# A change to a kernel

A Trainium2 kernel in raw Bass. Each change is traced through the code before it is run; then its result is given, and at the end why.

## The inputs

From the reference program:

~~~python
kernel_name = 'mk_gnn_preln_d4_gnn_r8_22ed6f'
~~~

The reference program's inputs, by name, type and shape:

~~~text
x: float32 [6250, 64]
src: int32 [200000]
dst: int32 [200000]
edge_attr_16: float32 [200000, 16]
edge_attr_8: float32 [200000, 8]
edge_weight: float32 [200000]
L0_gnn_W: float32 [3, 64, 64]
L0_gnn_b: float32 [3, 64]
L1_gnn_W1: float32 [64, 80]
L1_gnn_W2: float32 [64, 64]
L1_gnn_att_l: float32 [64]
L1_gnn_att_r: float32 [64]
L1_gnn_bias: float32 [64]
L1_gnn_ln_gamma: float32 [64]
L1_gnn_ln_beta: float32 [64]
L2_gnn_W1: float32 [136, 64]
L2_gnn_b1: float32 [64]
L2_gnn_W2: float32 [64, 64]
L2_gnn_b2: float32 [64]
L3_gnn_W: float32 [64, 64]
L3_gnn_attn_l: float32 [64]
L3_gnn_attn_r: float32 [64]
L3_gnn_bias: float32 [64]
~~~

## The kernel

This version passes the check below. Parts that the changes do not touch are left out, as marked.

~~~python
import math
from contextlib import ExitStack
import numpy as np
import concourse.bass as bass
from concourse import mybir
F32 = mybir.dt.float32
I32 = mybir.dt.int32
BF16 = mybir.dt.bfloat16
ALU = mybir.AluOpType
ACT = mybir.ActivationFunctionType
AX = mybir.AxisListType
P = 128
N_NODES = 6250
N_EDGES = 200000
D = 64
LAYERS = 3
D16, D8 = 16, 8
T = -(-N_NODES // P)
TP = -(-T // 4) * 4
NB = T + 1
KC = -(-N_EDGES // (P * 32)) * 32
SLAB = 16
GE = 2 * P
BODY = 16
LAG = 8
CA = 4
BODY_A = 8
NGR = KC // 2
NCH = NGR // BODY
NG = -(-(-(-N_EDGES // GE) + T - 1) // BODY) * BODY
PLACED = [2, 3, 5, 9, 15, 15]
ACT_BINS = 28
NS = 2 * 1024
SCHED = 7
SCHED_A = 4
PAY = 32
NO_DST = 8192
W_AT, SRC_AT, DST_AT, E16_AT, E8_AT = 0, 1, 2, 3, 19
ROW = D + 1
NGA = KC // CA
NA = -(-(-(-N_EDGES // (CA * P)) + T - 1) // BODY_A) * BODY_A
ITER_A = NA // BODY_A
RING_A = 8
PEELED_A = 9
RING = 4
COLS = RING * 2 * BODY
# ... lines 47 to 53 stand in the diff
SLOTS = 8
TILES_A_STEP = 4
STEPS_N = TP // 4
PAD_TILES = TP - T
NO_SCORE = -2.0 ** 60
BIG = 2.0 ** 100
START = 2.0 ** 90
# ... lines 61 to 73 stand in the diff
C_MID = C_PAD + PAD_TILES
C_ROW = C_MID + NB
# ... lines 76 to 79 left out
def need(eng, sem, value):
    if isinstance(value, int) and value <= 0:
        return
    eng.wait_ge(sem, value)
class Own:
    def __init__(self, eng, sem):
        self.eng, self.sem, self.n = eng, sem, 0
    def wait(self):
        need(self.eng, self.sem, self.n)
    def count(self, instruction):
        instruction.then_inc(self.sem, 1)
        self.n = self.n + 1
def build(nc, d, out):
    with ExitStack() as ctx:
        def sb(name, shape, dt=F32):
            return ctx.enter_context(nc.sbuf_tensor(name, shape, dt))
# ... lines 96 to 103 stand in the diff
        UZ = area[:, UZ_START:Y_START].rearrange("p (h t c) -> p h t c", h=2, c=D)
# ... lines 105 to 112 stand in the diff
        GA = area[:, G_START:GA_END].rearrange("p (s c) -> p s c", c=ROW)
        GA_groups = area[:, G_START:GA_END].rearrange("p (g s c) -> p g s c", s=CA, c=ROW)
        ACC = sb("ACC", [P, TP, ROW])
        small = {n: sb("n_" + n, [P, TP]) for n in
                 ("arg", "res", "r", "q", "a", "b", "c", "e", "er", "s")}
        args3, res3 = sb("args3", [P, 3, TP]), sb("res3", [P, 3, TP])
        sums_of = ACC[:, :, :].rearrange("p t c -> p (t c)")[:, 0:TP * D].rearrange("p (t c) -> p t c", c=D)
        W = sb("W", [P, 2 * NG])
        DL = sb("DL", [P, 2 * NG])
# ... lines 122 to 127 stand in the diff
        z_flat = Z[:, :, :].rearrange("p t c -> p (t c)")
        pack_at = TP * D - 2 * PIECE * PAY
        pack_buf = [z_flat[:, pack_at + h * PIECE * PAY:pack_at + (h + 1) * PIECE * PAY].rearrange("p (s c) -> p s c", c=PAY)
                    for h in range(2)]
        table_parts = UZ[:, :, :, :].rearrange("p h t c -> p (h t c)").bitcast(BF16)[:, 0:TP * 3 * D].rearrange(
            "p (t k c) -> p t k c", k=3, c=D)
# ... lines 134 to 140 stand in the diff
                                                       ("ends", "starts", "extra", "has", "floors", "first_grp"))
        cum_a = sb("cum_a", [P, NB])
        grp_i = sb("grp_i", [P, 3, NB], I32)
        TI = area[:, 0:NG]
        TIA = sb("TIA", [P, NA])
# ... lines 146 to 154 stand in the diff
        ident, tri = const[:, C_ID:C_ID + P], const[:, C_TRI:C_TRI + P]
        iota, ones = const[:, C_IOTA:C_IOTA + P], const[:, C_ONE:C_ONE + P]
        bins, groups = const[:, C_BIN:C_BIN + NB], const[:, C_GRP:C_GRP + SCHED]
# ... lines 158 to 197 left out
        RES = sb("RES", [P, LAG + NA + BODY_A])
# ... lines 199 to 250 left out
        packed = nc.dram_tensor("packed", (P, NS, PAY), F32).ap()
        e8_items = nc.dram_tensor("e8_items", (P, NG * 2 * D8), F32).ap()
        packed_rows = packed.rearrange("p s c -> (p s) c")
# ... lines 254 to 267 stand in the diff
        sched_made, sched_stored, sched_loaded = sem("sched_made"), sem("sched_stored"), sem("sched_loaded")
        pos_made = sem("pos_made")
# ... lines 270 to 272 left out
        unpacked = sem("unpacked")
# ... lines 274 to 278 left out
        table_made, table_stored = sem("table_made"), sem("table_stored")
# ... lines 280 to 297 left out
        GCN, ATT, MLP = "gcn", "att", "mlp"
# ... lines 299 to 302 left out
        ITEMS_BEFORE = [sum(n_items(m) for m in range(n)) for n in range(PASSES)]
# ... lines 304 to 311 left out
        def steps(eng, body, lag, on_chip=False):
            for u in range(BODY):
                body(u, 0, on_chip)
            if on_chip:
                with nc.Fori(1, NCH, engines=[eng.engine], hint_back_edge=True) as i:
                    body(None, i, True)
            with nc.Fori(NCH if on_chip else 1, ITER, engines=[eng.engine], hint_back_edge=True) as i:
# ... lines 319 to 325 stand in the diff
                for u in range(BODY_A):
                    body(u, first)
            with nc.Fori(2, ITER_A, engines=[eng.engine], hint_back_edge=True) as i:
# ... lines 329 to 331 left out
        class Tiles:
            def __init__(self, words, bits):
                self.words, self.bits = words, bits
            def __getitem__(self, at):
                return self.words[at] >> self.bits
        class Slots:
            def __init__(self, words):
                self.words = words
            def __getitem__(self, at):
                return self.words[at] & 63
        loads = [0]
        def values(eng, what, n, top):
            loads[0] += 1
# ... lines 345 to 352 stand in the diff
            if u % 4 == 2 or (u == 0 and isinstance(i, int)):
                eng.wait_ge(rows_here, (quad[(u + 2) // 4 if u else 0] & 1023) + (ROWS_BEFORE[n] + 1))
        def ds(start, size):
            return slice(start, start + size) if isinstance(start, int) else bass.ds(start, size)
        block = ctx.enter_context(nc.Block())
        @block.sync
        def _(sp):
            sp.dma_start(const[:, :], d["constants"]).then_inc(s_const, 16)
            sp.dma_start(dst_raw, d["dst"]).then_inc(s_dst, 16)
# ... lines 362 to 366 left out
            for h in range(2):
# ... lines 368 to 375 left out
                for k in range(h * D8, P, 2 * D8):
                    small_loads.append((we_f[k:k + D8, h, :], d["w2_1"][2 * D:2 * D + D8, :]))
            sp.wait_ge(cleared, 1)
            for to, what in small_loads:
                sp.dma_start(to, what).then_inc(s_w, 16)
# ... lines 381 to 390 stand in the diff
            sp.wait_ge(pos_made, 1)
            for h in range(2):
                sp.dma_start(slab[:, h, :, :], d["payload"][:, h * SLAB:(h + 1) * SLAB, :]).then_inc(slab_in[h], 16)
                sp.dma_start(slab_pos[:, h, :], pos[:, h * SLAB:(h + 1) * SLAB]).then_inc(slab_in[h], 16)
            for j in range(len(PLACED)):
                sp.wait_ge(pos_made, j + 1)
                with sp.Fori(max(sum(PLACED[:j]), 1), sum(PLACED[:j + 1])) as i:
                    for h in range(2):
                        sp.wait_ge(scattered[h], i * (16 * SLAB))
                        at = i * (2 * SLAB) + h * SLAB
                        sp.dma_start(slab[:, h, :, :], d["payload"][:, bass.ds(at, SLAB), :]).then_inc(slab_in[h], 16)
                        sp.dma_start(slab_pos[:, h, :], pos[:, bass.ds(at, SLAB)]).then_inc(slab_in[h], 16)
# ... lines 403 to 412 stand in the diff
                        end = min(BODY // 2 * (h + 1), fetched(n))
                        for q in range(BODY // 2 * h, end):
                            sp.wait_ge(gathered[LANDS[n]][q], i * 32 + (landed(n) + 32))
                            if PLAN[n][0] != ATT or q % 2 == 1:
                                sp.sem_inc(rows_here, 1)
                        if not last:
                            indices(i + 1, h)
                    for q in range(fetched(n), BODY):
                        if PLAN[n][0] == GCN:
                            sp.wait_ge(taken[q - fetched(n)], i + (n * NCH + 1))
                        else:
                            sp.wait_ge(taken_e, i + 1)
                        sp.sem_inc(rows_here, 1)
# ... lines 426 to 430 left out
            sp.wait_ge(out_made, 1)
            full = N_NODES // P
            sp.dma_start(out[0:full * P, :].rearrange("(t p) c -> p t c", p=P), X[:, 0:full, :]).then_inc(out_stored, 16)
            sp.dma_start(out[full * P:N_NODES, :], X[0:N_NODES - full * P, full, :]).then_inc(out_stored, 16)
            sp.wait_ge(out_stored, 32)
        @block.gpsimd
        def _(pool):
# ... lines 438 to 445 left out
            for n, (kind, kb) in enumerate(PLAN):
                used, before_n, each, late = {GCN: (agg_ready, ITEMS_BEFORE[n], 1, 0), ATT: (zr_ready, kb, 1, 0),
                                              MLP: (h_done, kb, 3, 2)}[kind]
                pool.wait_ge(table_stored, 16 * (n + 1))
                def gathers(i, slot):
                    for h in range(2):
                        pool.wait_ge(idx_ready[h], i * 16 + 16 * (n * NCH + 1))
# ... lines 453 to 476 left out
        def _(v):
# ... lines 478 to 491 left out
            def reduce64(to, what):
                own.wait()
                own.count(v.tensor_reduce(to, what, AX.X, ALU.add))
            def tt(to, a, b, op):
                own.wait()
                own.count(v.tensor_tensor(to, a, b, op))
# ... lines 498 to 509 left out
                own.count(v.memset(w, 0.0))
            own.wait()
# ... lines 512 to 519 stand in the diff
            v.wait_ge(s_dst, 16)
            own.count(v.tensor_scalar(pos_hi, dst_raw, 7, None, ALU.logical_shift_right))
            own.wait()
            v.tensor_scalar(bucket, pos_hi, float(T), None, ALU.min).then_inc(bucket_made, 1)
            v.wait_ge(bucket_made, 1)
            low = NB - ACT_BINS
            at0 = own.n
# ... lines 527 to 562 left out
            def item_words(ks, cum_of, bits, top, to):
                n_j = ks.shape[-1]
                by_tile = [P, n_j, T]
                before = before_flat[:, 0:n_j * T].rearrange("p (j t) -> p j t", t=T)
                f0, f1 = sched_f[:, 0, 0:n_j], sched_f[:, 1, 0:n_j]
                tt(before, cum_of[:, 0:T].unsqueeze(1).to_broadcast(by_tile), ks.unsqueeze(2).to_broadcast(by_tile), ALU.is_le)
                reduce64(f0, before)
                tt(before, before, extra[:, 0:T].unsqueeze(1).to_broadcast(by_tile), ALU.mult)
                reduce64(f1, before)
                tt(f1, ks, f1, ALU.subtract)
                ts(f1, f1, float(top), None, ALU.min)
                own.wait()
                own.count(v.scalar_tensor_tensor(to, f0, float(1 << bits), f1, ALU.mult, ALU.add))
# ... lines 576 to 590 stand in the diff
                c0, c1 = c1, c1 + units * 2 * SLAB
                here = slice(c0, c1)
                ps_mask, ps_scan = bank[3][:, 0:c1 - c0], bank[4][:, 0:c1 - c0]
                at0 = own.n
                with v.Fori(0, NB) as b:
# ... lines 596 to 619 left out
            at0 = own.n
            first, items_a = RES[:, LAG:LAG + NA], gid[:, 0:NA]
# ... lines 622 to 654 left out
            v.tensor_copy(ve[:, :], ps_x[1][:, 8:8 + D16]).then_inc(unpacked, 1)
            v.wait_ge(unpacked, 1)
# ... lines 657 to 691 left out
            def product_starts():
                own.wait()
                v.tensor_copy(small["res"][:, 0:1], small["r"][:, 0:1]).then_inc(mm_src, 1)
# ... lines 695 to 716 left out
            def run_pass(n):
# ... lines 718 to 727 left out
                def one_hot(g, u, q):
                    need(v, agg_ready, g + (gb - 7))
                    v.tensor_tensor(OHB[:, q, :, :], iota_b[:, :].unsqueeze(1).to_broadcast([P, 2, P]),
                                    DLw[:, 2 * u:2 * u + 2].unsqueeze(2).to_broadcast([P, 2, P]),
                                    ALU.is_equal).then_inc(oh_ready, 1)
# ... lines 733 to 743 stand in the diff
                    if u == 0:
                        v.wait_ge(code_ready, i + (n * (NCH + 1) + 1))
                    for tile in range(u * TILES_A_STEP, min((u + 1) * TILES_A_STEP, T)):
                        need(v, tile_used, j + max(tile - SLOTS + 1, 0))
                        v.tensor_scalar(tile_hot(tile), code, float(tile), None, ALU.is_equal).then_inc(tile_ready, 1)
                def take_rows(i):
                    v.wait_ge(tile_used, i * T + (n * NCH * T + T))
# ... lines 751 to 757 left out
                def choose_e(i):
                    need(v, code_spread_e, i)
                    at = i * (2 * BODY) + (2 * BODY - ON_CHIP_E)
                    move(chosen_e, SRC[:, ds(at, ON_CHIP_E)]).then_inc(chosen_ready_e, 1)
                def tile_hots_e(i, u):
# ... lines 763 to 765 left out
                    for tile in here:
                        need(v, tile_used_e, i * T + max(tile - RING_E + 1, 0))
                        v.tensor_scalar(tile_hot_e(tile), code_e, float(tile), None, ALU.is_equal).then_inc(tile_ready_e, 1)
# ... lines 769 to 774 left out
                def hidden(g, r, col):
# ... lines 776 to 778 left out
                    v.tensor_tensor(H[:, r, :, :], ps_e[r % 2][:, 0:2 * D].rearrange("p (s c) -> p s c", s=2),
                                    G_groups[:, bass.ds(col, 1), :, 0:D].rearrange("p a s c -> p (a s) c"), ALU.add).then_inc(h_done, 1)
# ... lines 781 to 797 left out
                def add_up(g, r, t):
# ... lines 799 to 805 left out
                    v.tensor_tensor(acc, acc, ps_a[r % 2][:, 0:ROW], ALU.add).then_inc(acc_done, 1)
                lag = {GCN: 1, MLP: 7}[kind]
                def step(u, i, t, cols, quad, on_chip):
# ... lines 809 to 813 left out
                    if kind == MLP:
                        first = hidden(g - 4, (u - 4) % 4, cols[u - 4 + LAG]) if live(4) else iter(())
# ... lines 816 to 831 left out
                        if on_chip and u == 13:
                            take_rows_e(i)
                        return
                    if on_chip:
                        tile_hots(i, u)
# ... lines 837 to 843 stand in the diff
                        add_up(g - lag, (u - lag) % 8, t[u - lag + LAG])
                def split_attributes(i):
                    need(v, el_ready, i * BODY + eb)
                    v.wait_ge(e8_in, i * 16 + 16)
                    raw = EB[:, :, :]
                    three = [P, BODY, 3, 2 * D8]
                    first, second, last = E8P[:, :, 0:6:2, :], E8P[:, :, 1:6:2, :], E8P[:, :, 6:8, :]
                    e0 = i * 4 + 1
                    v.tensor_copy(first, raw.unsqueeze(2).to_broadcast(three)).then_inc(split_done, 1)
# ... lines 853 to 855 left out
                    v.tensor_copy(second, e8_rest[:, :, :].unsqueeze(2).to_broadcast(three)).then_inc(split_done, 1)
# ... lines 857 to 861 left out
                def windows(i):
# ... lines 863 to 866 left out
                    if not last:
                        if kind == MLP:
                            split_attributes(i)
                        move(DLw[:, :], DL[:, bass.ds(i * (2 * BODY), 2 * BODY)]).then_inc(win_done, 1)
                    v.wait_ge(win_done, i + (WINDOWS[n] + (0 if last else 1)))
                def body(u, i, on_chip):
# ... lines 873 to 886 stand in the diff
                if n > 0:
                    if n != 1:
                        steps(v, body, lag, on_chip=True)
                        v.wait_ge(acc_done, gb + NG)
# ... lines 891 to 895 left out
                    at0 = own.n
                    for lo, hi, on_chip in ((1, NCH, True), (NCH, ITER, False)):
# ... lines 898 to 901 left out
                        at0 = at0 + UNPACK_A_OPS[0] * (hi - lo)
                        own.n = at0
                    for u in range(lag):
                        body(u, ITER, False)
                    v.wait_ge(acc_done, gb + NG)
                    v.wait_ge(unpacked, 2 * (ITER + ITER_A) + 1)
# ... lines 908 to 924 stand in the diff
                v.wait_ge(acc_done, gb + NG)
                v.wait_ge(unpacked, 2 * ITER + 1)
                own.wait()
            def att_pass(n):
                kb, gb, eb = PLAN[n][1], ITEMS_BEFORE[n], SHARED[n]
                slope = SLOPES[n]
                sr = small_ring
                own_score = EAV if n == 3 else MASK
                def own_scores(g, u, r, words):
                    need(v, v_ready, g * 2 + (2 * kb - 14))
                    if u % 4 == 0:
                        v.wait_ge(rows_here, (words[u + 3 + LAG] & 511) + (ROWS_BEFORE[n] + 1))
                    scores = GA_groups[:, bass.ds(words[u + LAG] & 63, 1), :, D].rearrange("p a s -> p (a s)")
                    v.tensor_tensor(EL[:, r, :], scores, own_score[:, ds(g * CA, CA)], ALU.add).then_inc(el_ready, 1)
# ... lines 939 to 947 left out
                def node_score(g, r, t):
                    need(v, of_edge, g + (kb - 7))
                    move(pair[:, r, 0:1], small["er"][:, bass.ds(t, 1)]).then_inc(b_done, 1)
# ... lines 951 to 959 left out
                def shift(g, r, u):
                    last, first = pair[:, (r - 1) % 8, 1:2], RESw[:, u + LAG:u + LAG + 1]
# ... lines 962 to 980 left out
                def weigh(g, r, slot):
                    v.wait_ge(p_ready, g + (kb + 1))
                    got = GA_groups[:, bass.ds(slot, 1), :, 0:D].rearrange("p a s c -> p (a s) c")
                    v.tensor_tensor(ZR_A[:, r % 2, :, 0:D], got,
                                    ZR_A[:, r % 2, :, D].unsqueeze(2).to_broadcast([P, CA, D]), ALU.mult).then_inc(zr_ready, 1)
# ... lines 986 to 992 left out
                def windows(i):
                    last = isinstance(i, int) and i == ITER_A
                    need(v, oh_ready, i * BODY_A + gb)
                    if not last:
                        move(DLw[:, :], DLA[:, ds(i * (CA * BODY_A), CA * BODY_A)]).then_inc(win_done, 1)
                    need(v, shift_ready, i * BODY_A + (kb - 2) if not isinstance(i, int) or i > 0 else kb)
                    move(RESw[:, :], RES[:, ds(i * BODY_A, BODY_A + LAG)]).then_inc(win_done, 1)
# ... lines 1000 to 1024 left out
                def body(u, i):
                    for u in range(BODY_A) if u is None else [u]:
                        if u == 0:
                            windows(i)
                            body.words = values(v, sched_a[0:1, ds(i * BODY_A, BODY_A + LAG)], BODY_A + LAG, T * 512 + 511)
                        step(u, i, body.words)
                clear_sums()
                steps_a(v, body, 5)
                v.wait_ge(acc_done, gb + NA)
                v.wait_ge(rows_here, ROWS_BEFORE[n + 1])
            def three_parts(parts, what, rest):
                own.wait()
                own.count(v.tensor_copy(parts[0], what))
                tt(rest, what, parts[0], ALU.subtract)
                own.wait()
# ... lines 1040 to 1046 stand in the diff
            layer_input()
            q_, r_, a_, b_, c_, e_, s_ = (nodes(small[k]) for k in ("q", "r", "a", "b", "c", "e", "s"))
# ... lines 1049 to 1112 left out
            reduce64(args3[:, 2, :], Z[:, :, :])
            own.wait()
            ask(v.tensor_scalar(nodes(A), args3[:, 2, :], 1e-30, None, ALU.max))
            own.count(v.tensor_copy(a_, nodes(R)))
# ... lines 1117 to 1123 stand in the diff
                    buf = pack_buf[h]
                    half = BODY // 2
                    v.wait_ge(pack_in[h], j * (16 * half) + 16 * half)
                    v.wait_ge(unpacked, j * 2 + (h + 1))
                    at = ds((j * 2 + h) * PIECE, PIECE)
# ... lines 1129 to 1144 stand in the diff
                for h in range(2):
                    buf = pack_buf[h]
                    half = BODY_A // 2
                    v.wait_ge(pack_in[h], j * (16 * half) + (16 * half + 8 * BODY * ITER))
                    v.wait_ge(unpacked, j * 2 + (2 * ITER + h + 1))
                    at = ds((j * 2 + h) * PIECE, PIECE)
                    tile_of = TIA[:, ds((j * 2 + h) * half, half)].unsqueeze(2).to_broadcast([P, half, CA])
# ... lines 1152 to 1154 left out
                    local = DLA[:, at].rearrange("p (g s) -> p g s", s=CA)
                    own.count(v.scalar_tensor_tensor(local, tile_of, -float(P), local, ALU.mult, ALU.add))
                    reduce64(EAV[:, at], prod16[:, :, :])
                    own.count(v.tensor_scalar(MASK[:, at], DLA[:, at], 0.0, None, ALU.is_lt))
                    stt(MASK[:, at], DLA[:, at], float(P - 1), MASK[:, at], ALU.is_gt, ALU.add)
                    ts(MASK[:, at], MASK[:, at], NO_SCORE, None, ALU.mult)
                    own.wait()
                    v.tensor_tensor(EAV[:, at], EAV[:, at], MASK[:, at], ALU.add).then_inc(unpacked, 1)
# ... lines 1163 to 1170 stand in the diff
            for layer in range(LAYERS):
                if layer:
                    product_ends()
                    reduce64(args3[:, 2, :], U[:, :, :])
# ... lines 1175 to 1179 left out
                    tt(r_, res3[:, 1, :], s_, ALU.mult)
                    own.count(v.tensor_copy(a_, res3[:, 2, :]))
# ... lines 1182 to 1193 stand in the diff
                tt(Z[:, :, :], sums_of, sums_of, ALU.mult)
                reduce64(args3[:, 0, :], Z[:, :, :])
                if layer + 1 < LAYERS:
                    stt(Z[:, :, :], sums_of, 0.0, sums_of, ALU.max, ALU.mult)
# ... lines 1198 to 1225 left out
            def attention(n):
# ... lines 1227 to 1232 left out
                v.memset(Y[:, T:TP, D:ROW], NO_SCORE).then_inc(table_made, 1)
# ... lines 1234 to 1250 left out
            v.tensor_copy(small["c"][:, 0:1], small["r"][:, 0:1]).then_inc(table_made, 1)
# ... lines 1252 to 1268 left out
        def _(a):
# ... lines 1270 to 1335 left out
                def body(u, i):
                    for u in range(BODY_A) if u is None else [u]:
                        if not isinstance(i, int) or 0 <= BODY_A * i + u - 1 < NA:
                            matrices(i * BODY_A + (u - 1), (u - 1) % 4, (u - 1) % 8)
                        if not isinstance(i, int) or 0 <= BODY_A * i + u - 3 < NA:
                            weights(i * BODY_A + (u - 3), (u - 3) % 8)
                steps_a(a, body, 3)
            def mlp_pass(n):
# ... lines 1344 to 1366 left out
                def load_e8(i):
                    need(a, split_done, i * 4)
                    a.dma_start(EB[:, :, :].rearrange("p g c -> p (g c)"),
                                e8_items[:, ds(i * (BODY * 2 * D8), BODY * 2 * D8)]).then_inc(e8_in, 16)
                def body(u, i, on_chip, last=False):
                    if u is None or u == 0:
                        body.quad = quads_of(a, i)
                    for u in range(BODY) if u is None else [u]:
                        if not isinstance(i, int) or 0 <= BODY * i + u - 1 < NG:
                            if u > 0:
                                need_rows(a, n, body.quad, u - 1, i)
                            transposed(i * BODY + (u - 1), (u - 1) % 8)
                        if u == 1 and not last:
                            load_e8(i + 1)
                        if on_chip:
                            if u < BODY - 1:
                                tiles(i, u + 1)
                            if u == BODY - 2:
                                codes(i + 1)
                            if u == BODY - 1:
                                tiles(i + 1, 0)
                a.wait_ge(quads_made, 1)
                for h in range(2):
                    a.wait_ge(e8_out[h], 16 * ITER)
# ... lines 1391 to 1402 left out
            def code_made(n, i):
                a.wait_ge(code_spread, i + (n * (NCH + 1) + 1))
                need(a, tile_ready, i * T + n * NCH * T)
                a.activation(code, ps_code[:, 0:ON_CHIP * P], ACT.Identity, bias=own_row).then_inc(code_ready, 1)
# ... lines 1407 to 1410 left out
            def second_pass():
                half = BODY_A // 2
                def fetch(j):
                    group = values(a, sched_a[0:1, ds(j * BODY_A + LAG, BODY_A)], BODY_A, T * 512 + 511)
                    for h in range(2):
                        a.wait_ge(unpacked, j * 2 + (2 * ITER + h))
                        for k in range(half):
                            a.dma_start(pack_buf[h][:, CA * k:CA * k + CA, :],
                                        packed_groups_a[:, bass.ds(group[h * half + k] & 511, 1), :, :].rearrange(
                                            "p a s c -> p (a s) c")).then_inc(pack_in[h], 16)
                a.wait_ge(table_made, 2)
# ... lines 1422 to 1426 left out
                with a.Fori(1, NCH) as i:
                    fetch(i + 4)
                    code_made(1, i + 1)
                for j in range(NCH + 4, ITER_A):
                    fetch(j)
# ... lines 1432 to 1438 stand in the diff
                        for k in range(half):
                            a.dma_start(pack_buf[h][:, 2 * k:2 * k + 2, :],
                                        packed_groups[:, bass.ds(group[h * half + k] & 1023, 1), :, :].rearrange("p a s c -> p (a s) c")).then_inc(pack_in[h], 16)
                def store_e8(j):
                    for h in range(2):
                        a.wait_ge(pack_in[h], j * (16 * half) + 16 * half)
# ... lines 1445 to 1486 stand in the diff
                b = NB - ACT_BINS - 1 + j
                need(a, signs_summed, j - 1)
# ... lines 1489 to 1494 left out
            for layer in range(LAYERS):
# ... lines 1496 to 1508 left out
                else:
                    a.wait_ge(sched_loaded, 32)
# ... lines 1511 to 1522 left out
        def _(pe):
# ... lines 1524 to 1557 left out
            def gcn_pass(n):
                def spread(i):
                    pe.wait_ge(chosen_ready, i + (n * (NCH + 1) + 1))
# ... lines 1561 to 1565 left out
                def rows_from_table(i, u):
# ... lines 1567 to 1569 left out
                    for tile in range(u * TILES_A_STEP, min((u + 1) * TILES_A_STEP, T)):
                        pe.wait_ge(tile_ready, i * T + (n * NCH * T + tile + 1))
                        for c in range(ON_CHIP):
                            o = pe.matmul(ps_rows[c // 2][:, c % 2 * 3 * D:(c % 2 + 1) * 3 * D],
                                          tile_hot(tile)[:, c * P:(c + 1) * P],
                                          table_parts[:, tile, :, :].rearrange("p k c -> p (k c)"),
                                          start=tile == 0 and c % 2 == 0, stop=tile == T - 1 and c % 2 == 1)
                        o.then_inc(tile_used, 1)
# ... lines 1578 to 1584 stand in the diff
                            rows_from_table(i, u)
                        if on_chip and u == 13:
                            spread(i + 1)
                        pe.wait_ge(oh_ready, g + (ITEMS_BEFORE[n] + 1))
                        sums(g, u % 8, u % 2, n, [G_groups[:, bass.ds(body.cols[u], 1), c, 0:D].rearrange("p a c -> p (a c)")
                                                  for c in range(2)], D)
                steps(pe, body, 0, on_chip=True)
# ... lines 1592 to 1603 stand in the diff
                pe.wait_ge(oh_ready, g + (ITEMS_BEFORE[n] + 1))
# ... lines 1605 to 1636 left out
                def body(u, i):
                    for u in range(BODY_A) if u is None else [u]:
                        def live(back):
                            return not isinstance(i, int) or 0 <= BODY_A * i + u - back < NA
                        g = i * BODY_A + u
                        if live(1):
                            transposes_a(g - 1, (u - 1) % 4, (u - 1) % 8)
                        if live(4):
                            sums_a(g - 4, (u - 4) % 4, (u - 4) % 8)
                        if live(1):
                            matrix(g - 1, (u - 1) % 8)
                        if live(2):
                            to_edges(g - 2, (u - 2) % 8)
# ... lines 1650 to 1710 left out
            pe.wait_ge(sched_loaded, 32)
# ... lines 1712 to 1777 left out
~~~

## The check

Each version is built for the chip and then run in the instruction-level simulator with its race detector on. The run must end, and the outputs must be finite and agree with the reference within bounds. A version can fail by a data race, a semaphore race, a deadlock, NaN or inf, wrong values, a read of memory that it has not written, or a refusal by the build. The simulator fills memory that was never written with NaN and refuses most reads of bytes that still belong to an earlier tile.

## Change 1, to the kernel above

~~~diff
--- before.py
+++ after.py
@@ -47,7 +47,7 @@
 ITER = NG // BODY
 PASSES = 6
 PIECE = BODY
-AHEAD = 5
+AHEAD = 2
 ON_CHIP = 4
 ON_CHIP_E = 2
 RING_E = 7
@@ -61,13 +61,13 @@
 MAX_NORM = 1.0 - 0.004
 ATANH_MAX = math.atanh(MAX_NORM)
 LN_EPS = 1e-5
-assert 7 * KC <= CA * NA + 2 * NG + BODY * 2 * D8 + COLS * ROW and RING_A * 2 * BODY * ROW <= COLS * ROW + 2 * TP * D + TP * ROW
+assert RING_A * 2 * BODY * ROW <= COLS * ROW + 2 * TP * D + TP * ROW
 assert STEPS_N % 2 == 1 and KC % (2 * BODY) == 0 and NCH % RING == 1
 assert NCH * BODY_A == NGA and (NCH - PEELED_A) % RING_A == 0 and NA - NGA <= RING_A * BODY_A - 2 * BODY_A
 assert P * SCHED_A >= NA + BODY_A and NGA < 512 and ITER_A == NCH + 6
 assert NG - NGR <= RING * BODY - BODY and NG - NGR >= T - 1
 assert max(PLACED) * 2 * SLAB <= 512 and sum(PLACED) * 2 * SLAB == KC and KC % (2 * SLAB) == 0
-assert NS * P >= N_EDGES and P * SCHED >= NG + BODY and P * SCHED >= NGR + 2 * BODY
+assert NS * P >= N_EDGES and P * SCHED >= NG + BODY and NCH == ITER - 3
 C_ID, C_TRI, C_IOTA, C_ONE, C_BIN, C_GRP = 0, P, 2 * P, 3 * P, 4 * P, 4 * P + NB
 C_GRP_A = C_GRP + SCHED
 C_PAD = C_GRP_A + SCHED_A
@@ -96,8 +96,9 @@
         def sem(name):
             return ctx.enter_context(nc.semaphore(name))
         X = sb("X", [P, TP, D])
-        MASK_END, SRCI_END = CA * NA, CA * NA + 2 * NG
-        G_START = SRCI_END + BODY * 2 * D8
+        MASK_END = CA * NA
+        EB_END = MASK_END + BODY * 2 * D8
+        G_START = max(EB_END, 7 * KC - COLS * ROW)
         UZ_START = G_START + COLS * ROW
         Y_START = UZ_START + 2 * TP * D
         area = sb("area", [P, Y_START + TP * ROW])
@@ -105,8 +106,7 @@
         U, Z = UZ[:, 0, :, :], UZ[:, 1, :, :]
         Y = area[:, Y_START:].rearrange("p (t c) -> p t c", c=ROW)
         MASK = area[:, 0:MASK_END]
-        SRCI = area[:, MASK_END:SRCI_END].bitcast(I32)
-        EB = area[:, SRCI_END:G_START].rearrange("p (g c) -> p g c", c=2 * D8)
+        EB = area[:, MASK_END:EB_END].rearrange("p (g c) -> p g c", c=2 * D8)
         G = area[:, G_START:UZ_START].rearrange("p (s c) -> p s c", c=ROW)
         G_groups = area[:, G_START:UZ_START].rearrange("p (g s c) -> p g s c", s=2, c=ROW)
         GA_END = G_START + RING_A * 2 * BODY * ROW
@@ -122,6 +122,7 @@
         SRC = sb("SRC", [P, KC + 2 * BODY], I32)
         EAV = sb("EAV", [P, CA * NA])
         DLA = sb("DLA", [P, CA * NA])
+        group_rows = DLA[:, 0:2 * BODY * PAY].rearrange("p (s c) -> p s c", c=PAY)
         bucket, mask, signs, rank, dst_raw, pos, pos_hi = (area[:, i * KC:(i + 1) * KC] for i in range(7))
         signs = signs.bitcast(BF16).rearrange("p (h c) -> p h c", h=2)
         dst_raw, pos, pos_hi = (w.bitcast(I32) for w in (dst_raw, pos, pos_hi))
@@ -134,7 +135,7 @@
         y_flat = Y[:, :, :].rearrange("p t c -> p (t c)")
         slab = y_flat[:, 0:2 * SLAB * PAY].rearrange("p (h s c) -> p h s c", h=2, c=PAY)
         slab_pos = sb("slab_pos", [P, 2, SLAB], I32)
-        itmp = sb("itmp", [P, 2, PIECE], I32)
+        itmp = sb("itmp", [P, 2, 2 * BODY], I32)
         prod16 = sb("prod16", [P, PIECE, D16])
         cnt, base, tot, grp, cum = (sb(n, [P, NB]) for n in ("cnt", "base", "tot", "grp", "cum"))
         ends, starts, extra, has, floors, first_grp = (sb(n, [P, NB]) for n in
@@ -146,9 +147,9 @@
         sums = sb("sums", [P, NB])
         before_flat = U[:, :, :].rearrange("p t c -> p (t c)")
         sched_f = sb("sched_f", [P, 2, SCHED])
-        sched_i = sb("sched_i", [P, 2, SCHED], I32)
+        sched_i = sb("sched_i", [P, SCHED], I32)
         sched_ai = sb("sched_ai", [P, SCHED_A], I32)
-        sched = sb("sched", [1, 2, P * SCHED + LAG], I32)
+        sched = sb("sched", [1, P * SCHED + LAG], I32)
         sched_a = sb("sched_a", [1, P * SCHED_A + LAG], I32)
         quads = sb("quads", [1, P * SCHED // 4], I32)
         const = sb("const", [P, C_ALL])
@@ -254,14 +255,14 @@
         packed_groups = packed.rearrange("p (g s) c -> p g s c", s=2)
         packed_groups_a = packed.rearrange("p (g s) c -> p g s c", s=CA)
         table = nc.dram_tensor("table", (P * TP, ROW), F32).ap()
-        sched_d = nc.dram_tensor("sched_d", (2 * P * SCHED,), I32).ap()
+        sched_d = nc.dram_tensor("sched_d", (P * SCHED,), I32).ap()
         sched_ad = nc.dram_tensor("sched_ad", (P * SCHED_A,), I32).ap()
         s_const, s_w, s_x, s_dst = sem("s_const"), sem("s_w"), sem("s_x"), sem("s_dst")
         first_rows = sem("first_rows")
         s_gid, win_done = sem("s_gid"), sem("win_done")
         cleared, quads_made = sem("cleared"), sem("quads_made")
         e8_out = [sem("e8_out0"), sem("e8_out1")]
-        e8_in, src_in, rows_here = sem("e8_in"), sem("src_in"), sem("rows_here")
+        e8_in, group_in, src_made, rows_here = sem("e8_in"), sem("group_in"), sem("src_made"), sem("rows_here")
         dve_done = sem("dve_done")
         counted, prefixes = sem("counted"), sem("prefixes")
         bucket_made, signs_summed = sem("bucket_made"), sem("signs_summed")
@@ -319,7 +320,6 @@
                 body(None, i, False)
             for u in range(lag):
                 body(u, ITER, False)
-        WORD_OF, FIRST_OF = range(2)
         TOP = T * 1024 + 1023
         def steps_a(eng, body, lag):
             for first in range(2):
@@ -345,8 +345,8 @@
             regs = [eng.alloc_register(f"v{loads[0]}_{j}") for j in range(n)]
             eng.load(regs, what)
             return [eng.snap(r, donate=True, min_val=0, max_val=top) for r in regs]
-        def items_of(eng, row, i, back, top):
-            return values(eng, sched[0:1, row, ds(i * BODY + (LAG - back), BODY + back)], BODY + back, top)
+        def items_of(eng, i, back, top):
+            return values(eng, sched[0:1, ds(i * BODY + (LAG - back), BODY + back)], BODY + back, top)
         def quads_of(eng, i):
             return values(eng, quads[0:1, ds(i * (BODY // 4), BODY // 4 + 1)], BODY // 4 + 1, NGR - 1)
         def need_rows(eng, n, quad, u, i):
@@ -381,10 +381,9 @@
             sp.dma_start(gid, d["group_ids"]).then_inc(s_gid, 16)
             sp.dma_start(X[:, 0:T, :], d["x"]).then_inc(s_x, 16)
             sp.wait_ge(sched_made, 2)
-            sp.dma_start(sched_d.rearrange("(r p j) -> p r j", p=P, j=SCHED), sched_i[:, :, :]).then_inc(sched_stored, 16)
+            sp.dma_start(sched_d.rearrange("(p j) -> p j", p=P), sched_i[:, :]).then_inc(sched_stored, 16)
             sp.wait_ge(sched_stored, 16)
-            sp.dma_start(sched[0:1, :, LAG:LAG + P * SCHED],
-                         sched_d.rearrange("(a r n) -> a r n", a=1, r=2)).then_inc(sched_loaded, 16)
+            sp.dma_start(sched[0:1, LAG:LAG + P * SCHED], sched_d.rearrange("(a n) -> a n", a=1)).then_inc(sched_loaded, 16)
             sp.dma_start(sched_ad.rearrange("(p j) -> p j", p=P), sched_ai[:, :]).then_inc(sched_stored, 16)
             sp.wait_ge(sched_stored, 32)
             sp.dma_start(sched_a[0:1, LAG:LAG + P * SCHED_A], sched_ad.rearrange("(a n) -> a n", a=1)).then_inc(sched_loaded, 16)
@@ -403,10 +402,10 @@
             for n in range(PASSES):
                 sp.wait_ge(table_made, n + 1)
                 sp.dma_start(table.rearrange("(p t) c -> p (t c)", p=P),
-                             Y[:, :, :].rearrange("p t c -> p (t c)")).then_inc(table_stored, 16)
+                             (Y if n else ACC)[:, :, :].rearrange("p t c -> p (t c)")).then_inc(table_stored, 16)
                 def indices(i, h):
                     if n == 0:
-                        sp.wait_ge(src_in, i * (16 * BODY) + 16 * BODY)
+                        sp.wait_ge(src_made, i + 1)
                     sp.dma_start(idx[:, h, :], SRC[:, ds(i * (2 * BODY) + BODY * h, BODY)]).then_inc(idx_ready[h], 16)
                 def rows_of(i, last):
                     for h in range(2):
@@ -512,8 +511,9 @@
             v.memset(we_f, 0.0).then_inc(cleared, 1)
             v.wait_ge(s_const, 16)
             own.count(v.memset(X[:, T:TP, :], 0.0))
-            own.count(v.memset(sched[:, :, :], 0))
+            own.count(v.memset(sched[:, :], 0))
             own.count(v.memset(sched_a[:, :], 0))
+            own.count(v.memset(SRC[:, KC:], 0))
             own.count(v.memset(rank, 0.0))
             own.count(v.tensor_copy(iota_b[:, :], iota))
             own.count(v.tensor_copy(ident_b[:, :], ident))
@@ -576,15 +576,9 @@
             item_counts(9, cum_a)
             item_words(groups_a, cum_a, 9, NGA - 1, sched_ai[:, :])
             item_counts(8, cum)
-            item_words(groups, cum, 10, NGR - 1, sched_i[:, WORD_OF, :])
-            by_tile = [P, SCHED, T]
-            before = before_flat[:, 0:SCHED * T].rearrange("p (j t) -> p j t", t=T)
-            tt(before, floors[:, 0:T].unsqueeze(1).to_broadcast(by_tile), groups.unsqueeze(2).to_broadcast(by_tile), ALU.is_lt)
-            tt(before, before, extra[:, 0:T].unsqueeze(1).to_broadcast(by_tile), ALU.mult)
-            reduce64(sched_f[:, 0, :], before)
-            tt(sched_f[:, 0, :], groups, sched_f[:, 0, :], ALU.add)
-            own.wait()
-            v.tensor_scalar(sched_i[:, FIRST_OF, :], sched_f[:, 0, :], float(NG - 1), 2.0, ALU.min, ALU.mult).then_inc(sched_made, 1)
+            item_words(groups, cum, 10, NGR - 1, sched_i[:, :])
+            own.wait()
+            v.tensor_copy(grp[:, 0:1], floors[:, 0:1]).then_inc(sched_made, 1)
             v.memset(itmp[:, :, :], 0).then_inc(sched_made, 1)
             c1 = 0
             for units in PLACED:
@@ -733,11 +727,11 @@
                 def attributes(g, u, r):
                     need(v, mt_ready, g + (eb - 7))
                     move(E8S[:, r, :], e8_flat[:, u, :]).then_inc(el_ready, 1)
-                def choose(i):
+                def choose(i, made=None):
                     need(v, code_spread, i + n * (NCH + 1))
                     at = i * (2 * BODY) + (2 * BODY - ON_CHIP)
                     if n == 0:
-                        v.wait_ge(src_in, i * (16 * BODY) + 16 * BODY)
+                        v.wait_ge(src_made, made)
                     move(chosen[:, :], SRC[:, ds(at, ON_CHIP)]).then_inc(chosen_ready, 1)
                 def tile_hots(i, u):
                     j = i * T + n * NCH * T
@@ -837,7 +831,7 @@
                     if live(0):
                         weighted_one_hot(g, u, i, u % 8, quad)
                     if on_chip and u == 10:
-                        choose(i + 1)
+                        choose(i + 1, body.made(i))
                     if on_chip and u == 13:
                         take_rows(i)
                     if live(lag):
@@ -873,14 +867,15 @@
                     for u in range(BODY) if u is None else [u]:
                         if u == 0:
                             windows(i)
-                            words = items_of(v, WORD_OF, i, LAG, TOP)
+                            words = items_of(v, i, LAG, TOP)
                             body.t, body.cols = Tiles(words, 10), Slots(words)
                             if kind != MLP:
                                 body.quad = quads_of(v, i)
                         step(u, i, body.t, body.cols, body.quad, on_chip)
                 body.quad = None
+                body.made = lambda i: i + 2
                 if kind == GCN:
-                    choose(0)
+                    choose(0, 1)
                 if kind == MLP:
                     choose_e(0)
                 clear_sums()
@@ -908,17 +903,26 @@
                     own.wait()
                     return
                 unpack(AHEAD)
+                sources(AHEAD)
                 for u in range(BODY):
                     body(u, 0, True)
+                ops = UNPACK_OPS + SOURCE_OPS
                 at0 = own.n
-                with v.Fori(1, ITER - AHEAD) as i:
-                    own.n = (i - 1) * UNPACK_OPS + at0
+                with v.Fori(1, NCH - AHEAD) as i:
+                    own.n = (i - 1) * ops + at0
                     unpack(i + AHEAD)
+                    sources(i + AHEAD)
                     body(None, i, True)
-                own.n = at0 + UNPACK_OPS * (ITER - AHEAD - 1)
-                with v.Fori(ITER - AHEAD, NCH) as i:
-                    body(None, i, True)
-                with v.Fori(NCH, ITER) as i:
+                at0 = at0 + ops * (NCH - AHEAD - 1)
+                body.made = lambda i: NCH
+                for lo, hi, on_chip in ((NCH - AHEAD, NCH, True), (NCH, ITER - AHEAD, False)):
+                    with v.Fori(lo, hi) as i:
+                        own.n = (i - lo) * UNPACK_OPS + at0
+                        unpack(i + AHEAD)
+                        body(None, i, on_chip)
+                    at0 = at0 + UNPACK_OPS * (hi - lo)
+                own.n = at0
+                with v.Fori(ITER - AHEAD, ITER) as i:
                     body(None, i, False)
                 for u in range(lag):
                     body(u, ITER, False)
@@ -1040,7 +1044,7 @@
                 own.count(v.tensor_copy(parts[1], rest))
                 tt(parts[2], rest, parts[1], ALU.subtract)
             v.wait_ge(sched_loaded, 32)
-            words_of = sched[0:1, WORD_OF, LAG:LAG + P * SCHED].rearrange("a (n f) -> a n f", f=4)
+            words_of = sched[0:1, LAG:LAG + P * SCHED].rearrange("a (n f) -> a n f", f=4)
             v.tensor_scalar(quads[0:1, :], words_of[:, :, 1], 1023, None, ALU.bitwise_and).then_inc(quads_made, 1)
             v.wait_ge(quads_made, 1)
             v.wait_ge(s_x, 16)
@@ -1117,7 +1121,10 @@
             layer_factors(0, args3[:, 2, :])
             own.count(layer_rows(0, ACC[:, :, 0:D]))
             own.wait()
+            own.count(v.memset(ACC[:, :, D:ROW], 0.0))
+            own.wait()
             v.tensor_copy(small["e"][:, :], small["r"][:, :]).then_inc(first_rows, 1)
+            v.tensor_copy(small["c"][:, :], small["r"][:, :]).then_inc(table_made, 1)
             own.wait()
             def unpack(j):
                 for h in range(2):
@@ -1129,16 +1136,18 @@
                     tile_of = TI[:, ds((j * 2 + h) * half, half)].unsqueeze(2).to_broadcast([P, half, 2])
                     own.count(move(W[:, at], buf[:, :, W_AT]))
                     own.count(move(DL[:, at], buf[:, :, DST_AT].bitcast(I32)))
+                    local = DL[:, at].rearrange("p (g s) -> p g s", s=2)
                     own.wait()
-                    local = DL[:, at].rearrange("p (g s) -> p g s", s=2)
-                    own.count(v.scalar_tensor_tensor(local, tile_of, -float(P), local, ALU.mult, ALU.add))
-                    own.count(v.tensor_scalar(itmp[:, 1, :], buf[:, :, SRC_AT].bitcast(I32), 7, None,
-                                              ALU.logical_shift_right))
-                    own.count(v.tensor_scalar(itmp[:, 0, :], buf[:, :, SRC_AT].bitcast(I32), P - 1, None,
-                                              ALU.bitwise_and))
-                    own.wait()
-                    v.scalar_tensor_tensor(SRCI[:, at], itmp[:, 0, :], float(TP), itmp[:, 1, :],
-                                           ALU.mult, ALU.add).then_inc(unpacked, 1)
+                    v.scalar_tensor_tensor(local, tile_of, -float(P), local, ALU.mult, ALU.add).then_inc(unpacked, 1)
+            def sources(j):
+                v.wait_ge(group_in, j * 16 + 16)
+                need(v, src_made, j)
+                words = group_rows[:, :, SRC_AT].bitcast(I32)
+                own.count(v.tensor_scalar(itmp[:, 0, :], words, P - 1, None, ALU.bitwise_and))
+                own.count(v.tensor_scalar(itmp[:, 1, :], words, 7, None, ALU.logical_shift_right))
+                own.wait()
+                v.scalar_tensor_tensor(SRC[:, ds(j * (2 * BODY), 2 * BODY)], itmp[:, 0, :], float(TP), itmp[:, 1, :],
+                                       ALU.mult, ALU.add).then_inc(src_made, 1)
             UNPACK_A_OPS = [0]
             def unpack_a(j):
                 at_start = own.n
@@ -1163,8 +1172,10 @@
                 if not UNPACK_A_OPS[0]:
                     UNPACK_A_OPS[0] = own.n - at_start
             counted_0 = own.n
+            sources(0)
+            SOURCE_OPS = own.n - counted_0
             unpack(0)
-            UNPACK_OPS = own.n - counted_0
+            UNPACK_OPS = own.n - counted_0 - SOURCE_OPS
             v.wait_ge(unpacked, 3)
             own.wait()
             own.count(v.memset(Y[:, :, D:ROW], 0.0))
@@ -1182,12 +1193,15 @@
                     layer_factors(layer, args3[:, 2, :])
                     layer_rows(layer, Y[:, :, 0:D]).then_inc(table_made, 1)
                 else:
-                    own.wait()
-                    v.tensor_copy(Y[:, :, 0:D], ACC[:, :, 0:D]).then_inc(table_made, 1)
                     for j in range(1, AHEAD):
+                        sources(j)
                         unpack(j)
                 v.wait_ge(table_made, layer + 1)
-                three_parts([table_parts[:, :, k, :] for k in range(3)], Y[:, :, 0:D], sums_of)
+                if layer:
+                    three_parts([table_parts[:, :, k, :] for k in range(3)], Y[:, :, 0:D], sums_of)
+                else:
+                    three_parts([table_parts[:, :, k, :] for k in range(3)], ACC[:, :, 0:D], Y[:, :, 0:D])
+                    v.wait_ge(table_stored, 16)
                 run_pass(layer)
                 if layer + 1 < LAYERS:
                     product_starts()
@@ -1432,7 +1446,7 @@
             def first_pass():
                 half = BODY // 2
                 def fetch(j):
-                    group = items_of(a, WORD_OF, j, 0, TOP)
+                    group = items_of(a, j, 0, TOP)
                     for h in range(2):
                         need(a, unpacked, j * 2 + h)
                         need(a, e8_out[h], j * 16)
@@ -1445,42 +1459,32 @@
                         at = ds((j * 2 + h) * (half * 2 * D8), half * 2 * D8)
                         a.dma_start(e8_items[:, at].rearrange("p (s c) -> p s c", c=D8),
                                     pack_buf[h][:, :, E8_AT:E8_AT + D8]).then_inc(e8_out[h], 16)
-                def to_groups(i):
-                    first = items_of(a, FIRST_OF, i, 0, 2 * NG - 2)
-                    need(a, src_in, i * (16 * BODY))
-                    for q in range(BODY):
-                        a.dma_start(SRC[:, ds(i * (2 * BODY) + 2 * q, 2)],
-                                    SRCI[:, bass.ds(first[q], 2)]).then_inc(src_in, 16)
+                def fetch_groups(j):
+                    need(a, src_made, j)
+                    a.dma_start(group_rows, packed[:, ds(j * (2 * BODY), 2 * BODY), :]).then_inc(group_in, 16)
                 for h in range(2):
                     a.wait_ge(scattered[h], KC // (2 * SLAB) * 16 * SLAB)
+                fetch_groups(0)
                 a.wait_ge(first_rows, 1)
                 fetch(0)
                 for j in range(AHEAD + 1):
+                    fetch_groups(j + 1) if j < AHEAD else None
                     store_e8(j)
                     if j < AHEAD:
                         fetch(j + 1)
-                    if j == RING - 1:
-                        to_groups(0)
-                a.wait_ge(unpacked, 2 * AHEAD + 1)
-                to_groups(1)
                 code_made(0, 0)
-                def each(i, fetching):
+                def each(i, sources):
                     a.wait_ge(unpacked, (i + AHEAD) * 2 + 3)
-                    if fetching:
-                        fetch(i + AHEAD + 1)
-                    to_groups(i + 2)
+                    if sources:
+                        fetch_groups(i + AHEAD + 1)
+                    fetch(i + AHEAD + 1)
                     code_made(0, i + 1)
-                    if fetching:
-                        store_e8(i + AHEAD + 1)
+                    store_e8(i + AHEAD + 1)
                 each(0, True)
-                with a.Fori(1, ITER - AHEAD - 1) as i:
+                with a.Fori(1, NCH - AHEAD - 1) as i:
                     each(i, True)
-                each(ITER - AHEAD - 1, False)
-                for i in range(ITER - AHEAD, NCH):
-                    to_groups_now = i + 2 <= NCH
-                    if to_groups_now:
-                        to_groups(i + 2)
-                    code_made(0, i + 1)
+                with a.Fori(NCH - AHEAD - 1, NCH) as i:
+                    each(i, False)
             a.wait_ge(s_const, 16)
             a.wait_ge(bucket_made, 1)
             for j in range(ACT_BINS + 1):
@@ -1578,7 +1582,7 @@
                 spread(0)
                 def body(u, i, on_chip):
                     if u is None or u == 0:
-                        body.cols = Slots(items_of(pe, WORD_OF, i, 0, TOP))
+                        body.cols = Slots(items_of(pe, i, 0, TOP))
                     for u in range(BODY) if u is None else [u]:
                         g = i * BODY + u
                         if on_chip:
@@ -1592,12 +1596,12 @@
             def with_tiles(step):
                 def body(u, i, on_chip):
                     if u is None:
-                        t = Tiles(items_of(pe, WORD_OF, i, LAG, TOP), 10)
+                        t = Tiles(items_of(pe, i, LAG, TOP), 10)
                         for u in range(BODY):
                             step(u, i, t, on_chip)
                     else:
                         if u == 0:
-                            body.t = Tiles(items_of(pe, WORD_OF, i, LAG, TOP), 10)
+                            body.t = Tiles(items_of(pe, i, LAG, TOP), 10)
                         step(u, i, body.t, on_chip)
                 return body
             def transposes(g, q, r, n):
~~~

### Trace

1. Hunks in order.
 - `AHEAD` 5 to 2. The asserts drop the 7*KC bound and add `NCH == ITER - 3`.
 - `area` is laid out again: SRCI is gone, and EB and G move.
 - `group_rows` is a new view of DLA. `itmp` is widened; `sched`, `sched_i` and `sched_d` lose a row.
 - `src_in` is replaced by `group_in` and `src_made`.
 - Table 0 is stored from ACC, and `indices` waits on `src_made`.
 - `SRC[:, KC:]` is memset, and the FIRST words are removed.
 - `choose` takes `made`, and the pass 0 loops on Vector are regrouped.
 - `unpack` shrinks and `sources` is added. The first `table_made` comes earlier.
 - `three_parts` of layer 0 reads ACC and uses Y as scratch.
 - The Activation `first_pass` is rewritten. PE callers lose the row argument.

2. Constants. T=49, TP=52, NB=50, KC=1568, NGR=784, NCH=49. NG = 782+48 = 830, rounded up to 832, so ITER=52 and 49 == 52-3 holds. P*SCHED = 896 >= 848. COLS*ROW = 8320.

3. Layout. MASK_END=1760, EB_END=2016, G_START = max(2016, 10976-8320) = 2656, UZ_START=10976, Y_START=17632, end 21012. The seven setup arrays end at 7*1568 = 10976, exactly where U begins. Does `before_flat` (U) damage `pos` while SP still reads it? No, since `pos` ends at 9408 and `pos_hi` at 10976. GA ends at 2656+16640 = 19296, below 21012. TI (0:832) and EB (1760:2016) are disjoint, and both lie below G. The layout closes.

4. Could a gather into G (2656:10976) hit `pos` while a slab DMA reads it? Gathers need `idx_ready`, and the index DMA needs `src_made >= 1`. That needs `group_in >= 16`, and `fetch_groups(0)` follows Activation's waits on both `scattered[h]` at 49*256. Every scatter, and every slab load behind it, has then finished.

5. Meaning of SRC. The old code copied, for each group, the sources from the first item that uses it. The new code reads `packed[:, ds(j * 32, 32), :]`, slots 2g and 2g+1 of groups 16j..16j+15. `packed_groups` is `p (g s) c` with s=2, the same slots. Do pad slots hold NaN? 784 groups of 256 are 200704 positions, equal to KC*P, and all KC payload columns are scattered, so every slot is written if the positions form a permutation (those lines are left out). The formula `(w & 127)*TP + (w >> 7)` is the old one.

6. SRC tail. The last `choose` is i+1=49: at = 49*32+28 = 1596, size 4, inside KC+32 = 1600. These columns are now memset to 0, a valid node code, and the memset is counted in `own` and waited on long before.

7. Schedule store. `item_words` ends in a counted instruction. Then come `own.wait()` and the copy into `grp[:, 0:1]` with `sched_made`. SP waits for 2, so `sched_i`, `sched_ai` and the memset of `sched` are complete. The copy changes `grp` column 0 after its last printed use; later left-out lines might read `grp`, which the printed code does not show. The `itmp` memset is ordered before `sources` through `sched_made`, `sched_loaded` and `v.wait_ge(sched_loaded, 32)`.

8. Table 0. `layer_rows` into ACC is counted and waited on, column D is memset and waited on, and then `table_made` becomes 1. That is one increment, as before, so later counts stand. SP's DMA reads ACC. `three_parts` reads ACC too, and its scratch is `Y[:, :, 0:D]`, not ACC. `clear_sums` could race with the store DMA, but `v.wait_ge(table_stored, 16)` stands before `run_pass`. The later `own.wait()` calls in `three_parts` put both ACC reads first. The slab in Y was consumed by the scatters, by step 4. `table_parts` takes 9984 bf16 = 4992 words, and `pack_buf` begins at 3328+2304 = 5632. No overlap.

9. The uncounted write to `small["c"]`: a later write is ordered by `v.wait_ge(table_made, 1)` in layer 0. Whether its old value is wanted after pass 0 lies in left-out lines.

10. `group_rows`. The DMA of j waits `src_made >= j`; `sources(j)` waits `group_in >= 16j+16`. One DMA is in flight at a time, so the Trainium skill's warning (DMA page) about two DMAs sharing a semaphore does not bite. In `sources`, `own.wait()` covers both `itmp` writes and both reads of `group_rows` before the increment, and `need(v, src_made, j)` protects `itmp` from the previous round. DLA is next written by `unpack_a` in pass 1, after all of these. Other DLA use before `first_rows` does not appear in printed lines.

11. Start-up. Activation: `fetch_groups(0)`, `fetch(0)`, `fetch_groups(1)` (src_made 1), `store_e8(0)`, `fetch(1)`, `fetch_groups(2)` (src_made 2), `store_e8(1)`, `fetch(2)`, `store_e8(2)`, `code_made(0,0)`. Vector: `sources(0)`, `unpack(0)`, `sources(1)`, `unpack(1)`, `choose(0,1)`, `unpack(2)`, `sources(2)`. `unpacked` starts at 1, so after these it is 7. `fetch(2)` needs 4 and 5, available after `unpack(1)`. No cycle.

12. Steady state. `each(0)` waits for 7, then fetches groups 3 and items 3. Vector i=1 runs `unpack(3)` and `sources(3)`, for which `fetch(3)` precedes `code_made(0,1)`. `code_made(0,1)` needs `choose(1)`, issued at u=10 of i=0, with made=2, already reached. Middle trip i=20: `each` waits 47 = 1+2*23, Vector having done `unpack(22)`; it fetches 23. Closes.

13. Ends. `each(i, True)` for 0..45 fetches groups 3..48, while Vector's 1..46 performs `sources` 3..48. `src_made` ends at 49, and SP's last index wait is 49. Then `each(46..48, False)` fetches 49, 50, 51, and Vector unpacks 49, 50 at i=47, 48 and 51 at i=49. `each(48)` waits 103 = 1+2*51, met by `unpack(50)`. Final `unpacked` is 105 = 2*52+1, and `e8_out` is 16*52. `code_made` reaches 49 as in the old version. Loop 50..51 and the tail need nothing new.

14. `choose` in the loops. For i<=46, made=i+2<=48 while `sources(i+2)` has given at least i+2. For i=47, 48 made is 49. SP at `rows_of(i+1)` may wait for `src_made` i+3, which Vector supplies at the top of trip i, before `body`. `body.made` is set before first use for every kind.

15. `own` counts. `sources` adds 2 and `unpack` adds 4, so `ops`=6. Loop one has 46 trips, and `at0` advances by 6*(49-2-1) = 276. The next two loops add 4*2 and 4*1. In `unpack`, `own.wait()` precedes the incrementing instruction and covers the W and DL moves out of `pack_buf`, so refilling on `unpacked` is safe.

16. Weighing. Every printed wait has its increment, and every moved buffer has an ordering line. The riskiest new access is `clear_sums` writing ACC while table 0 is stored from it, closed by `v.wait_ge(table_stored, 16)`. What stays open is unseen use of `grp`, `small["c"]` or DLA. The forecast is a pass.

Verdict before the run: it passes the check (chance of passing: 84 in 100).

### Result

The version failed with a data race.

~~~text
RaceCondition: Single-core race (core 0)
WRITE(area) without proper synchronization with prior op READ(area) that updates e8_out0 to 832, but this WRITE only waited on e8_out0 >= 816. The prior op is SDMA packets on HWDGE queue of Activation (qActDynamicHW) engines 0,1,2,3,4,5,6,7,8,9,10,11,12,13,14,15 (#983 on engine 0).
Prior Instruction I-23677 : ACT DMACopy out=[dt.float32@e8_items_set:R[Activation_tmp_23675][[13312, 128], [8, 16], [1, 8]], R64[Activation_bcreg1_lo:Activation_bcreg1_hi]] in=[dt.float32@area_set+16627:[[21012, 128], [32, 16], [1, 8]], R64[Activation_bcreg1_lo:Activation_bcreg1_hi]] queue=qActDynamicHW mode=Copy oob_is_err=True cce_op=AluOpType.bypass single_packet=False ant_dge_precooked=True  update:S[e8_out0]+=16
Current Instruction I-12047 : DVE TensorTensor wait:S[dve_done]>=2151 out=[dt.float32@area_set+14304:[[21012, 128], [1, 3328]]] in=[dt.float32@ACC_set:[[3380, 128], [1, 3328]], dt.float32@ACC_set:[[3380, 128], [1, 3328]]] op=AluOpType.mult  update:S[dve_done]++1
~~~

## Trying a fix

The message sets a DMA read against a Vector write. The read is `store_e8(51)` for h=0, which raises `e8_out0` to 16*52 = 832. It starts at `area` word 16627 = 10976+5632+19, the `E8_AT` column of `pack_buf[0]`. The write is `tt(Z[:, :, :], sums_of, sums_of, ALU.mult)` from 14304, over the same words. Vector knows only 816, through `unpack(51)`: `fetch(51)` waited for 51*16. Formerly the later `to_groups` DMAs followed that store on Activation's queue. In one ring their writes come after its read, and pass 0 waited on `src_in`. The change removes `to_groups`, so `store_e8(i + AHEAD + 1)` in `each(48, False)` is pass 0's last Activation DMA. A repair must make Vector wait for both halves at 16*ITER. The end of pass 0 precedes every later write to Z; a wait only in Activation would not order Vector.

~~~diff
--- before.py
+++ after.py
@@ -929,4 +929,6 @@
                 v.wait_ge(acc_done, gb + NG)
                 v.wait_ge(unpacked, 2 * ITER + 1)
+                for h in range(2):
+                    v.wait_ge(e8_out[h], 16 * ITER)
                 own.wait()
             def att_pass(n):
~~~

Both semaphores end pass 0 at 832 and no printed line raises them later, so the new waits cover every read of `pack_buf` by the stores. The last stores need `fetch(51)` and `code_made(0, 49)`, whose `choose` and tile work Vector has issued before the waits, so no cycle appears. The second pass is also ordered, through `table_made`. The remaining risk is a fault in later passes, or in left-out uses of the moved buffers, that this race hid. Chance of passing: 85 in 100.

The patched version passed the check.

The run confirms that waiting at 832 for both halves clears the race, and the check finds no other fault behind it; the patched version was not run on a chip. That a repair "must make Vector wait for both halves at 16*ITER" was too strict: the kernel before the change ordered the pair by waits on later DMAs of the same rings, without a wait by Vector on `e8_out`. The patch cures the fault. It gives up a possible overlap: work between the end of pass 0 and the first write of Z may no longer run beside the last stores. The same waits just before `tt(Z[:, :, :], sums_of, sums_of, ALU.mult)` would also order that write.

## Why change 1 failed

A read by a DMA ends, for another engine, only at a wait that covers it. Within one ring a later packet's write comes after an earlier packet's read, so a wait on a later DMA can cover that read. Before the change `choose(49)` made Vector wait for the `src_in` of `to_groups(49)`, which followed the last store. On a chip nothing orders the pair either, so edge attributes could be overwritten before they are stored, though trips 49 to 51 leave a margin.

The trace in hindsight. Step 13 counted rightly but stopped short. It wrote that "`e8_out` is 16*52" at the end and never asked which wait reaches that count before Z is written again. Step 15 had "refilling on `unpacked` is safe", which holds for the refill, since `fetch` also waits for `e8_out`; but the step looked at no other write of those bytes. Step 16 checked that "Every printed wait has its increment", not that every last read has a wait. Its claim that "every moved buffer has an ordering line" was false: `pack_buf` moves with Z in the new layout of `area`, and no line ordered its last read before the write of Z. Its claim that only unseen uses of `grp`, `small["c"]` or DLA stayed open was false.

No step listed what the removed `src_in` waits had ordered besides SRC. The printed waits for 16*ITER stand in `mlp_pass` on Activation, and the end of pass 0 waited for `acc_done`, `unpacked` and Vector's own `dve_done` only. Step 8 had even placed `pack_buf` at words that lie inside Z. The counts of `unpacked`, `src_made` and `own` hold on recounting, and the patched version leaves them as they were.

To carry over. When a change removes the later DMAs of a queue together with the waits on them, check which earlier DMA reads those waits also covered. Follow the last DMA that reads a reused buffer to a wait ahead of the next write of those bytes.
